# A change to a kernel

A Trainium2 kernel in raw Bass. Each change is traced through the code before it is run; then its result is given, and at the end why.

## The inputs

From the reference program:

~~~python
kernel_name = 'mk_decoder_preln_d1_seqx_r8_495d3c'
~~~

The reference program's inputs, by name, type and shape:

~~~text
x: float32 [4, 256, 256]
ctx_512: float32 [4, 256, 64]
L0_attn_Wqkv: float32 [768, 256]
L0_attn_Wout: float32 [256, 256]
L0_xattn_Wq: float32 [64, 64]
L0_xattn_Wk: float32 [64, 64]
L0_xattn_gamma_raw: float32 []
L0_ffn_gate_w: float32 [256, 64]
L0_ffn_bias: float32 [64]
L0_ffn_w_gate: float32 [64, 256, 96]
L0_ffn_w_up: float32 [64, 256, 96]
L0_ffn_w_down: float32 [64, 96, 256]
L0_ffn_ws_gate: float32 [256, 96]
L0_ffn_ws_up: float32 [256, 96]
L0_ffn_ws_down: float32 [96, 256]
~~~

## The kernel

This version passes the check below. Parts that the changes do not touch are left out, as marked.

~~~python
from contextlib import ExitStack
import numpy as np
import concourse.bass as bass
from concourse import mybir
F32 = mybir.dt.float32
BF16 = mybir.dt.bfloat16
I32 = mybir.dt.int32
ALU = mybir.AluOpType
ACT = mybir.ActivationFunctionType
AX = mybir.AxisListType.X
P = 128
B, S, E = 4, 256, 256
T = B * S
NT = T // P
TPB = S // P
H, D = 16, 16
# ... lines 17 to 19 left out
NE, KE, FF = 64, 6, 96
NG, KG = 8, 4
CAP = 2 * (2 * 128 * KE // NE)
CP = 64
SCALE = 2.5
NP = NE // 2
EPG = 8
PPG = EPG // 2
NSM = NE // EPG
# ... lines 29 to 41 stand in the diff
NEG = -1e30
TERMS_Q = (0, 0, 0, 1, 1, 2)
TERMS_K = (0, 1, 2, 0, 1, 0)
KT = len(TERMS_Q) * D
HPC = P // D
# ... lines 47 to 55 left out
S_UNITS = [("S", 0, 0), ("S", 0, 1), ("S", 1, 0), ("S", 1, 1), ("S", 1, 2), ("S", 1, 3)]
T_UNITS = [("T", 1, 0), ("T", 0, 0), ("T", 0, 1), ("T", 1, 1), ("T", 0, 2), ("T", 0, 3)]
# ... lines 58 to 61 left out
NORMS = []
# ... lines 63 to 77 left out
AREAS["gen"] += [("pos", NG2 - 1)]
AREAS["proj"] += [("sd", 1)]
# ... lines 80 to 86 stand in the diff
        def sb(name, shape, dt=F32):
            return ctx.enter_context(nc.sbuf_tensor(name, shape, dt))
        def pb(name, shape):
            return ctx.enter_context(nc.psum_tensor(name, shape, F32))
        def sem(name):
            return ctx.enter_context(nc.semaphore(name))
        res = sb("res", [P, NT, E])
        rows = sb("rows", [P, NT, ROW])
        x3 = rows[:, :, 0:E]
        meta = rows[:, :, E:ROW].rearrange("p t (e v) -> p t e v", v=2)
        x3T = sb("x3T", [P, 2, T])
        adj = sb("adj", [P, NT, S])
        ring = sb("ring", [P, RA, 2, 2, 2, FF])
        ring_dn = sb("ring_dn", [P, RA, 2, E])
        identf = sb("identf", [P, P])
        identb = sb("identb", [P, P], BF16)
        tri = sb("tri", [P, P], BF16)
        ones = sb("ones", [P, P], BF16)
# ... lines 105 to 110 left out
        keep = sb("keep", [P, 4, NE])
        mv = sb("mv", [P, 3, TPB, 2])
        st6 = sb("st6", [P, TPB, 6])
        rstd = sb("rstd", [P, 3, TPB])
        srs = sb("srs", [P, TPB])
        gam = sb("gam", [P, 4])
# ... lines 117 to 123 stand in the diff
            n = int(np.prod(shape))
            words = n if dt != BF16 else (n + 1) // 2
            a = arena[:, at[phase]:at[phase] + words]
            at[phase] += words
            if dt != F32:
                a = a.bitcast(dt)
            names = "abcde"[:len(shape)]
            if len(shape) > 1:
                a = a.rearrange(f"p ({' '.join(names)}) -> p {' '.join(names)}",
                                **{k: v for k, v in zip(names[1:], shape[1:])})
            return a
        AT = "attention"
        wqkv = cut(AT, 2, 3 * E)
        cosb = cut(AT, S)
        sinb = cut(AT, S)
        xn = cut(AT, 2, TPB, E)
# ... lines 140 to 151 stand in the diff
        kst = [cut(AT, H, S, dt=BF16), kst1, late[:, 1]]
        vaug = cut(AT, 3, TPB, H, 32)
# ... lines 154 to 157 left out
        prob = cut(AT, 6, 1024)
        oT = cut(AT, 4, S)
        otok = cut(AT, TPB, E)
        onT = cut(AT, 2, S)
        rec = cut(AT, TPB, H)
        mix = otok
# ... lines 164 to 168 left out
        MO = "moe"
# ... lines 170 to 184 left out
        selb = cut(MO, 2 * NT - 1, NE, dt=BF16)
        wsel = cut(MO, NT, NE)
        wsum = cut(MO, NT)
        kept = cut(MO, NT, NE)
        goal = cut(MO, NT, NE)
# ... lines 190 to 210 stand in the diff
        fin = cut(MO, NZ, E)
        unit = pb("unit", [P, 2, 1024])
        proj = pb("proj", [P, 1024])
        gen = pb("gen", [P, 512])
        outp = pb("outp", [P, 512])
# ... lines 216 to 222 stand in the diff
        z_zeroed = sem("z_zeroed")
        ring_in = [sem(f"ring_in{i}") for i in range(RP)]
        slots_in = [sem(f"slots_in{i}") for i in range(NX)]
# ... lines 226 to 229 left out
        full = {a: sem(f"{a}_full") for a in AREAS}
        free = {"gen": sem("gen_free"), "proj": sem("proj_free"), "out": sem("out_free"),
                "unit": [sem("unit_free0"), sem("unit_free1")]}
# ... lines 233 to 244 stand in the diff
        index_ready = sem("index_ready")
        xt_full, xt_free, gu_full, act_ready, hid_ready, ht_full, ht_free, y_full, y_free = (
            sem(n) for n in ("xt_full", "xt_free", "gu_full", "act_ready", "hid_ready", "ht_full", "ht_free",
                             "y_full", "y_free"))
        fin_ready = sem("fin_ready")
        def filled(eng, area, name):
            eng.wait_ge(full[area], nth(area, name) + 1)
        def emptied(eng, area, name):
            n = nth(area, name)
            if area == "unit":
                eng.wait_ge(free["unit"][n % 2], n // 2 + 1)
            else:
                eng.wait_ge(free[area], n + 1)
        def unit_free(name):
            return free["unit"][nth("unit", name) % 2]
        def unit_at(name):
# ... lines 261 to 270 stand in the diff
        @block.sync
        def _(sp):
# ... lines 273 to 284 left out
            sp.dma_start(wsgu[:, :, :], ws_gu.rearrange("(c p) n -> p c n", p=P)).then_inc(moe_in, 16)
            sp.dma_start(wsdn[:, :], ws_dn).then_inc(moe_in, 16)
            sp.dma_start(biasb[:, :], bias.to_broadcast((P, NE))).then_inc(moe_in, 16)
# ... lines 288 to 320 stand in the diff
                        zv = z_dram.rearrange("(t p k) n -> t p k n", p=P, k=8)
                        for t in range(NT):
# ... lines 323 to 328 stand in the diff
                    ring_fill(p)
            def slots(g):
                if g >= NX:
                    sp.wait_ge(xt_full, PPG * (g - NX + 1))
                    sp.wait_ge(index_ready, g - NX + 1)
# ... lines 334 to 340 stand in the diff
                slots(g)
            for p in range(RP, NP):
                sp.wait_ge(y_full, p - RP + 1)
                ring_fill(p)
                if p % PPG == 0 and p // PPG < NSM:
                    slots(p // PPG)
            for s in range(NY):
                sp.wait_ge(scattered[s], 16 * (NP // NY))
            zv = z_dram.rearrange("(t p k) n -> t p k n", p=P, k=8)
            ov = out.rearrange("(t p) e -> t p e", p=P)
            def rows_in(i):
                t, cols = PIECES[i]
# ... lines 353 to 363 left out
        def _(pe):
# ... lines 365 to 420 left out
            def t_unit(b, key):
                _, kt, u = key
                claim("unit", (key, b))
                w = S - kt * P
                for j in range(1024 // w):
# ... lines 426 to 437 stand in the diff
                for j in range(4):
                    mm(outp[32 * j:32 * j + 32, c0:c0 + S], vaug[:, b % 3, 0, 4 * hg + j, :],
# ... lines 440 to 455 left out
            def units(n):
                def step(b):
# ... lines 458 to 464 stand in the diff
                        s_unit(b, S_UNITS[n])
                    if b >= 1 and n >= 3:
                        pv(b - 1, n - 3)
                return step
            def last_outputs(b):
# ... lines 470 to 531 left out
            def positions(n):
# ... lines 533 to 538 left out
                for j in range(t1):
                    last = mm(gen[:, t0 * NE:t1 * NE], ones[:, :] if j else tri[:, :], sf[:, (NT - 1 - j + t0) * NE:(NT - 1 - j + t1) * NE], start=(j == 0), stop=(j == t1 - 1))
# ... lines 541 to 559 stand in the diff
                    pe.wait_ge(hid_ready, p - 1)
# ... lines 561 to 565 left out
            def hidden(p):
# ... lines 567 to 569 left out
                nc.tensor.transpose(outp[0:FF, 0:P], hid[:, p % 2, :], identf[:, :]).then_inc(ht_full, 1)
            def down(p):
                pe.wait_ge(ht_free, p + 1)
# ... lines 573 to 580 stand in the diff
                   "D1a": adjacency_turned, "D1b": heads_by_token, "D1d": heads_by_dim, "D1e": project_out,
                   "D3a": transpose_x3, "D3b": router, "Sa": shared_in, "Sc": shared_out, "P": positions, **{f"U{n}": units(n) for n in range(6)}}
# ... lines 583 to 606 left out
        def _(sc):
            steps = [0]
            act_fn = nc.scalar.activation
            def link(ins):
                steps[0] += 1
                ins.then_inc(act_step, 1)
                sc.wait_ge(act_step, steps[0])
# ... lines 614 to 616 left out
            def similarity():
                sc.wait_ge(gamma_in, 16)
                act_fn(gam[:, 1:2], gam[:, 0:1], ACT.Sigmoid).then_inc(gamma_sig, 1)
                for u in range(2):
                    filled(sc, "unit", ("sim", u))
# ... lines 622 to 646 stand in the diff
                    filled(sc, "proj", ("otok", b - 1))
                nc.scalar.copy(oT[:, 2 * half:2 * half + 2, :].rearrange("p g s -> p (g s)"), outp[:, :]).then_inc(free["out"], 1)
            def exponentials(n):
                def step(m):
                    if m == 0:
                        return
                    b = m - 1
                    key = T_UNITS[n]
                    filled(sc, "unit", (key, b))
                    if b == 0 and n == 0:
                        filled(sc, "unit", ("sim", 1))
                    if b >= 1 and n == 0:
                        filled(sc, "out", (1, b - 1))
                    act_fn(prob[:, n, :], unit_at((key, b)), ACT.Exp, scale=D ** -0.5).then_inc(unit_free((key, b)), 1)
                    if n == 5:
                        head_outputs(b, 0)
                return step
            def last_outputs(m):
                if m >= 1:
                    head_outputs(m - 1, 1)
            def output_dims(b):
# ... lines 668 to 673 stand in the diff
                filled(sc, "gen", ("lg", b))
                nc.scalar.copy(logit[:, TPB * b:TPB * b + TPB, :], gen[:, 0:TPB * NE].rearrange("p (t e) -> p t e", t=TPB)).then_inc(free["gen"], 1)
            def scores(n):
# ... lines 677 to 681 left out
                act_fn(score[:, tiles, :], logit[:, tiles, :], ACT.Sigmoid).then_inc(score_ready, 1)
            def shared_silu(n):
# ... lines 684 to 696 stand in the diff
                    sc.wait_ge(gu_full, q + 1)
                    if q >= 2:
                        sc.wait_ge(hid_ready, q - 1)
# ... lines 700 to 708 left out
        def _(gp):
            steps = [0]
            def link(ins):
                steps[0] += 1
                ins.then_inc(pool_step, 1)
                gp.wait_ge(pool_step, steps[0])
            pool = nc.gpsimd
            link(pool.memset(cexp[:, 0:1], -0.5))
            link(pool.memset(identf[:, :], 0.0))
            pool.affine_select(out=identf[:, :], in_=identf[:, :], compare_op=ALU.not_equal, fill=1.0,
# ... lines 719 to 739 stand in the diff
                    end = pool.affine_select(out=sel, in_=sel, compare_op=ALU.not_equal, fill=1.0, base=-16 * j,
                                             pattern=[[-1, H], [0, P]], channel_multiplier=1)
                    if j < 2:
                        link(end)
                end.then_inc(const_ready, 1)
# ... lines 745 to 755 stand in the diff
                link(pool.memset(tri[:, :], 1.0))
                link(pool.affine_select(out=tri[:, :], in_=tri[:, :], compare_op=ALU.is_ge, fill=0.0, base=-1,
                                        pattern=[[1, P]], channel_multiplier=-1))
                link(pool.memset(ones[:, :], 1.0))
# ... lines 760 to 767 stand in the diff
                    return
                gp.wait_ge(shuffled, b)
                pool.tensor_tensor(qks, qks, sinb.unsqueeze(1).broadcast_to((P, 4, S)), ALU.mult).then_inc(sin_done, 1)
            def rope_sum(b):
                if b >= 1:
                    gp.wait_ge(sin_done, b + 1)
                    emptied(gp, "proj", ("qk", b))
                    pool.tensor_tensor(qkc, qkc, qks, ALU.add).then_inc(roped, 1)
# ... lines 776 to 809 stand in the diff
                link(pool.memset(epick, 3 * NEG))
                link(pool.memset(cand[:, :, NE:], 3 * NEG))
                pool.memset(selb[:, 0:NT - 1, :], 0.0).then_inc(pick_ready, 1)
            placements = [(t, k) for t in range(NT) for k in range(KE)]
            def place_rows(n):
                if n and len(placements) == NT * KE:
                    gp.wait_ge(blank_out, 16)
                for _ in range(min(n, len(placements))):
                    t, k = placements.pop(0)
                    gp.wait_ge(place_ready, [t0 <= t < t1 for t0, t1 in GROUPS].index(True) + 1)
# ... lines 820 to 840 stand in the diff
                pool.indirect_dma_start(out=z_dram, out_offset=bass.IndirectOffsetOnAxis(ap=rowi[:, p:p + 1], axis=0),
# ... lines 842 to 847 left out
        def _(ve):
            steps = [0]
            v = nc.vector
            def mark(ins):
                steps[0] += 1
                ins.then_inc(dve_step, 1)
                return steps[0]
            def need(n):
                ve.wait_ge(dve_step, n)
            def link(ins):
                need(mark(ins))
            def adjacency():
                rounds = (TOPA - 1) // 8
                col = (TOPA - 1) % 8
                for t in range(0, NT, 2):
                    ve.wait_ge(sim_ready, t // 4 + 1)
                    last = [0, 0]
                    for r in range(rounds + 1):
# ... lines 866 to 870 left out
                        for i in range(2):
                            if r < rounds:
# ... lines 873 to 879 stand in the diff
                        if i == 0:
                            end = mark(ins)
                    ins.then_inc(adj_row, 1)
# ... lines 883 to 889 left out
            def fill(n):
                for _ in range(n):
                    at_tile[0] = max(at_tile[0], next(filler))
            def stats(kind, b, src):
                k = int(kind[2]) - 1
# ... lines 895 to 932 stand in the diff
                if b >= 1:
                    ve.wait_ge(part2, b)
                pv = proj[:, :].rearrange("p (m s) -> p m s", m=4)
                ins = v.stream_shuffle(qks.rearrange("p m s -> p (m s)"), proj[:, :], [i ^ HPC for i in range(32)])
# ... lines 937 to 940 left out
                v.tensor_tensor(qkc, pv, cosb.unsqueeze(1).broadcast_to((P, 4, S)), ALU.mult).then_inc(free["proj"], 1)
# ... lines 942 to 944 left out
            def rope_sum(b):
# ... lines 946 to 949 left out
                v.tensor_tensor(qkc, qkc, qks, ALU.add).then_inc(roped, 1)
# ... lines 951 to 961 stand in the diff
                    if b >= 2:
                        filled(ve, "unit", (T_UNITS[-1], b - 2))
                    v.tensor_copy(nmT, genb[:, 0:S]).then_inc(free["gen"], 1)
            def maxima(i):
                def step(b):
                    if b == B:
                        return
                    key = S_UNITS[i]
                    _, t, u = key
                    n = P * (t + 1)
                    c = 1024 // n
                    filled(ve, "unit", (key, b))
                    v.tensor_reduce(nmax[:, t, c * u:c * u + c], unit_at((key, b)).rearrange("p (h k) -> p h k", k=n), axis=AX,
                                    op=ALU.max, negate=True).then_inc(unit_free((key, b)), 1)
                return step
# ... lines 977 to 989 left out
                v.tensor_tensor(adj_of(b), adj_of(b), gen[:, :].rearrange("p (t e) -> p t e", t=TPB), ALU.add).then_inc(free["gen"], 1)
# ... lines 991 to 998 left out
            def attention_residual(b):
                filled(ve, "gen", ("att", b))
                v.tensor_tensor(rows_of(b), rows_of(b), gen[:, :].rearrange("p (t e) -> p t e", t=TPB), ALU.add).then_inc(free["gen"], 1)
# ... lines 1002 to 1021 stand in the diff
                done = mark(v.tensor_tensor(sbias[:, ts], score[:, ts], biasb[:, :].unsqueeze(1).broadcast_to((P, nt, NE)), ALU.add))
# ... lines 1023 to 1103 left out
                v.tensor_tensor_scan(fl(rank[:, ts]), fl(keep[:, 0:nt, :]), fl(kept[:, ts]), 0.0, ALU.mult, ALU.add).then_inc(free["gen"], 1)
# ... lines 1105 to 1130 left out
                v.tensor_tensor(r, r, of, ALU.add).then_inc(free["proj"] if n else unit_free(("sd", 0)), 1)
            def slot_meta(g):
                ve.wait_ge(slots_in[g % NX], 32 * (g // NX + 1))
                if g == 0:
                    ve.wait_ge(moe_pads, 1)
# ... lines 1136 to 1149 stand in the diff
                if stage == "G":
                    route_some(b)
# ... lines 1152 to 1160 left out
            for p in range(NP + 3):
                if p < NP:
# ... lines 1163 to 1169 stand in the diff
                    if q >= 2:
                        ve.wait_ge(ht_full, q - 1)
                    v.tensor_tensor(hid[:, q % 2, :], act[:, q % 2, :], unit[:, 1, (q % 2) * 512 + FF:(q % 2) * 512 + 2 * FF], ALU.mult).then_inc(hid_ready, 1)
# ... lines 1173 to 1180 left out
            shared_add(1)
            for i, (t, cols) in enumerate(PIECES):
# ... lines 1183 to 1190 stand in the diff
    ang = np.concatenate([ang, ang], axis=-1).T
    sign = np.where(np.arange(D) % 2 == 0, -1.0, 1.0).astype(np.float32)[:, None]
    cos, sin = np.cos(ang).astype(np.float32), (np.sin(ang) * sign).astype(np.float32)
    return np.repeat(cos, HPC, axis=0), np.repeat(sin, HPC, axis=0)
# ... lines 1195 to 1204 left out
    ins = {
        "x": a(x).reshape(T, E),
        "cosT": cos, "sinT": sin,
        "ctxT": a(ctx_512).reshape(T, DC).T,
        "wxT": _np.stack([a(L0_xattn_Wq).T, a(L0_xattn_Wk).T]),
        "wqkvT": _np.concatenate([w.reshape(HPC, 2, D, E).transpose(1, 2, 0, 3).reshape(E, E) for w in wqk] + [a(L0_attn_Wqkv)[2 * E:]]).T,
# ... lines 1211 to 1229 left out
~~~

## The check

Each version is built for the chip and then run in the instruction-level simulator with its race detector on. The run must end, and the outputs must be finite and agree with the reference within bounds. A version can fail by a data race, a semaphore race, a deadlock, NaN or inf, wrong values, a read of memory that it has not written, or a refusal by the build. The simulator fills memory that was never written with NaN and refuses most reads of bytes that still belong to an earlier tile.

## Change 1, to the kernel above

~~~diff
--- before.py
+++ after.py
@@ -29,13 +29,13 @@
 GROUPS = ((0, 4), (4, 6), (6, 8))
 NG2 = len(GROUPS)
 RA = 8
-RP = 16
+RP = 22
 ROW = 3 * E // 2
 SLOTS = NE * CAP
 FAR = 16384
 NX = 4
 NY = 8
-NZ = 4
+NZ = 8
 PIECES = [(t, slice(0, E)) for t in range(NT - 1)] + [(NT - 1, slice(0, E // 2)), (NT - 1, slice(E // 2, E))]
 WARM = 14
 EPS = 1e-5
@@ -80,7 +80,6 @@
 def nth(area, name):
     return AREAS[area].index(name)
 def decoder_kernel(nc, x, cosT, sinT, ctxT, wxT, wqkvT, woT, gamma, gate_w, bias, w_gu, w_dn, ws_gu, ws_dn, out):
-    qk_dram = nc.dram_tensor("qk_parts", [B, 2, 3, P, TPB * S], BF16, kind="Internal").ap()
     slot_dram = nc.dram_tensor("slot_rows", [SLOTS, ROW], F32, kind="Internal").ap()
     z_dram = nc.dram_tensor("expert_rows", [T * 8, E], F32, kind="Internal").ap()
     with ExitStack() as ctx:
@@ -117,7 +116,10 @@
         blank = sb("blank", [P, ROW])
         zero = blank[:, 0:E]
         cexp = sb("cexp", [P, 2])
-        ARENA = 31680
+        shift = sb("shift", [P, 3, TPB])
+        grow = sb("grow", [P, TPB])
+        nmean = sb("nmean", [P, TPB])
+        ARENA = 31744
         arena = sb("arena", [P, ARENA])
         at = {"attention": 0, "moe": 0}
         def cut(phase, *shape, dt=F32):
@@ -140,12 +142,13 @@
         xnT = cut(AT, 2, 2, S)
         qkc = cut(AT, 4, S)
         qks = cut(AT, 4, S)
-        parts = cut(AT, 3, 4, S, dt=BF16)
+        parts = [cut(AT, 3, 4, S, dt=BF16),
+                 ring_dn[:, RA - 6:].rearrange("p r e n -> p (r e n)")[:, 0:6 * S].bitcast(BF16).rearrange("p (j a s) -> p j a s", j=3, a=4)]
         qst1, kst1 = cut(AT, H, S, dt=BF16), cut(AT, H, S, dt=BF16)
         simS = cut(AT, NT, S)
         work = cut(AT, 2, S)
         wo = cut(AT, 2, E)
-        masks = cut(AT, P, dt=BF16)
+        masks, masksT = cut(AT, P, dt=BF16), cut(AT, P, dt=BF16)
         sel = cut(AT, H, P, dt=BF16)
         late = ring[:, RA - 6:].rearrange("p r e c g f -> p (r e c g f)")[:, 0:H * S].bitcast(BF16).rearrange("p (a h s) -> p a h s", a=2, h=H)
         qst = [cut(AT, H, S, dt=BF16), qst1, late[:, 0]]
@@ -190,21 +193,20 @@
         rank = cut(MO, NT, NE)
         top8 = cut(MO, NT, 8)
         place = cut(MO, NT, 8, dt=I32)
-        assert at["moe"] <= 7680
+        assert at[MO] <= 7680
+        xg = arena[:, 0:NX * PPG * ROW].rearrange("p (x q w) -> p x q w", x=NX, q=PPG)
+        at[MO] = NX * PPG * ROW + PPG * (ROW + 4)
+        base = at[MO]
+        ring2 = cut(MO, RP - RA, 2 * 2 * 2 * FF + 2 * E)
         hsh = cut(MO, T)
         ssh = cut(MO, T)
         rowi = cut(MO, NP, dt=I32)
         wslot = cut(MO, NP)
-        xg = cut(MO, NX, PPG, ROW)
-        xg_flat = arena[:, at[MO] - NX * PPG * ROW:at[MO] + PPG * (ROW + 4)]
         xgT = cut(MO, 2, 2, P)
         act = cut(MO, 2, FF)
         hid = cut(MO, 2, FF)
         hidT = cut(MO, 2, P)
         yrow = cut(MO, NY, E)
-        base = at[MO]
-        ring2 = cut(MO, RP - RA, 2, 2, 2 * FF)
-        ring2_dn = cut(MO, RP - RA, 2, E)
         assert at[MO] <= ARENA
         at[MO] = base
         zin = cut(MO, NZ, KE, E)
@@ -216,7 +218,6 @@
         genb = gen[:, :].bitcast(BF16)
         x_in = [sem(f"x_in{b}") for b in range(B)]
         ctx_in, gamma_in, rope_in, wqkv_in, wo_in, moe_in = (sem(n) for n in ("ctx_in", "gamma_in", "rope_in", "wqkv_in", "wo_in", "moe_in"))
-        parts_out = [[sem(f"parts_out{b}_{j}") for j in range(3)] for b in range(B)]
         stack_in = [sem(f"stack_in{b}") for b in range(B)]
         blank_out = sem("blank_out")
         placed = [sem(f"placed{k}") for k in range(KE)]
@@ -233,12 +234,11 @@
         ident_ready, pads_ready, const_ready, order_ready, pick_ready, moe_pads = (
             sem(n) for n in ("ident_ready", "pads_ready", "const_ready", "order_ready", "pick_ready", "moe_pads"))
         zero_ready = sem("zero_ready")
-        gamma_sig = sem("gamma_sig")
-        var_ready, rstd_ready = sem("var_ready"), sem("rstd_ready")
+        gamma_sig, gamma_ready, vaug_ready = sem("gamma_sig"), sem("gamma_ready"), sem("vaug_ready")
+        var_ready, norm_ready, spread_ready = sem("var_ready"), sem("norm_ready"), sem("spread_ready")
         xn_ready, shuffled, sin_done, roped, part0, rest_ready, part1, part2 = (
             sem(n) for n in ("xn_ready", "shuffled", "sin_done", "roped", "part0", "rest_ready", "part1", "part2"))
-        shift_ready, prob_ready, sim_ready, adj_half, adj_row = (
-            sem(n) for n in ("shift_ready", "prob_ready", "sim_ready", "adj_half", "adj_row"))
+        shift_ready, sim_ready, adj_row = (sem(n) for n in ("shift_ready", "sim_ready", "adj_row"))
         x3_ready = sem("x3_ready")
         score_ready, sel_ready, place_ready = sem("score_ready"), sem("sel_ready"), sem("place_ready")
         sh_act = sem("sh_act")
@@ -261,10 +261,12 @@
             return unit[:, nth("unit", name) % 2, :]
         def gate_up_weights(p):
             s = p % RP
-            return ring[:, s].rearrange("p e c g f -> p e c (g f)") if s < RA else ring2[:, s - RA]
+            if s < RA:
+                return ring[:, s].rearrange("p e c g f -> p e c (g f)")
+            return ring2[:, s - RA, 0:8 * FF].rearrange("p (e c n) -> p e c n", e=2, c=2)
         def down_weights(p):
             s = p % RP
-            return ring_dn[:, s] if s < RA else ring2_dn[:, s - RA]
+            return ring_dn[:, s] if s < RA else ring2[:, s - RA, 8 * FF:].rearrange("p (e n) -> p e n", e=2)
         def probs_at(key):
             return prob[:, T_UNITS.index(key), :]
         block = ctx.enter_context(nc.Block())
@@ -288,33 +290,21 @@
             def ring_fill(p):
                 sp.dma_start(gate_up_weights(p).rearrange("p e c n -> p (e c n)"), w_gu[p]).then_inc(ring_in[p % RP], 16)
                 sp.dma_start(down_weights(p)[0:FF].rearrange("p e n -> p (e n)"), w_dn[p]).then_inc(ring_in[p % RP], 16)
-            def store(b, j):
+            def stack(b, j):
                 sp.wait_ge((part0, part1, part2)[j], b + 1)
-                sp.dma_start(qk_dram[b, :, j].rearrange("a p n -> p a n"), parts[:, j].rearrange("p (a c) s -> p a (c s)", a=2)).then_inc(parts_out[b][j], 16)
-            def load(b, newest):
-                sp.wait_ge(parts_out[b][newest], 16)
                 for a, dst, terms in ((0, qst, TERMS_Q), (1, kst, TERMS_K)):
-                    for n, m in ((0, 3), (3, 2), (5, 1)):
-                        if max(terms[n:n + m]) != newest:
-                            continue
-                        to = dst[b % 3][n * D:(n + m) * D].rearrange("p h s -> p (h s)")
-                        src = qk_dram[b, a].rearrange("j (d h) n -> (j d) (h n)", d=D)
-                        if m > 1 and terms[n] == terms[n + 1]:
-                            src = src[terms[n] * D:(terms[n] + 1) * D].unsqueeze(0).broadcast_to((m, D, H * S))
-                        else:
-                            src = src[terms[n] * D:(terms[n] + m) * D]
-                        sp.dma_start(to, src).then_inc(stack_in[b], 16)
-            later = {("A2d", 1): range(0, 1), ("A2d", 2): range(1, RA - 6), ("D3a", 1): range(RA - 6, RA), ("D3a", 3): range(RA, RP)}
+                    src = parts[b % 2][:, j, 2 * a:2 * a + 2, :].rearrange("p c s -> p (c s)")
+                    for n, term in enumerate(terms):
+                        if term == j:
+                            to = dst[b % 3][n * D:(n + 1) * D].rearrange("p (g c) s -> p g (c s)", c=2)
+                            sp.dma_start(to, src).then_inc(stack_in[b], 16)
+            later = {("A2d", 1): range(0, 1), ("A2d", 2): range(1, RA - 6), ("D3a", 1): range(RA - 6, RA + 5), ("D3a", 3): range(RA + 5, RP)}
             for stage, b in STEPS:
                 if stage == "A2d":
                     if b >= 3:
                         filled(sp, "unit", (T_UNITS[-1], b - 3))
-                    store(b, 0)
-                    store(b, 1)
-                    load(b, 0)
-                    store(b, 2)
-                    load(b, 1)
-                    load(b, 2)
+                    for j in range(3):
+                        stack(b, j)
                     if b == B - 1:
                         sp.wait_ge(zero_ready, 1)
                         sp.dma_start(slot_dram.rearrange("(a p) w -> p a w", p=P), blank[:, :].unsqueeze(1).broadcast_to((P, SLOTS // P, ROW))).then_inc(blank_out, 16)
@@ -323,6 +313,7 @@
                             sp.dma_start(zv[t, :, 0:KE, :], zero[:, :].unsqueeze(1).broadcast_to((P, KE, E))).then_inc(z_zeroed, 16)
                 if (stage, b) == ("D3a", 1):
                     filled(sp, "unit", (T_UNITS[-1], 2))
+                    sp.wait_ge(adj_row, B)
                 if (stage, b) == ("D3a", B - 1):
                     filled(sp, "gen", ("att", B - 1))
                 for p in later.get((stage, b), ()):
@@ -334,7 +325,6 @@
                 for e in range(2):
                     src = slot_dram[g * EPG * CAP:(g + 1) * EPG * CAP].rearrange("(q e s) w -> e s q w", e=2, s=CAP)[e]
                     sp.dma_start(xg[CP * e:CP * e + CAP, g % NX], src).then_inc(slots_in[g % NX], 16)
-            sp.wait_ge(moe_pads, 1)
             for k in range(KE):
                 sp.wait_ge(placed[k], 16 * NT)
             for g in range(NX):
@@ -426,12 +416,13 @@
                     h = 1024 // w * u + j
                     area = unit_at((key, b))[:, j * w:(j + 1) * w]
                     mm(area, kst[b % 3][0:KT, h, kt * P:(kt + 1) * P], qst[b % 3][0:KT, h, kt * P:S], start=True, stop=False)
+                    mm(area[:, 0:P], identb[:, :], masksT, start=False, stop=False)
                     last = mm(area, sel[:, h, :], nmT[:, kt * P:S], start=False, stop=True)
                 last.then_inc(full["unit"], 1)
             def pv(b, hg):
                 key0, key1 = ("T", 0, hg), ("T", 1, hg // 2)
-                order = T_UNITS
-                pe.wait_ge(prob_ready, 6 * b + max(order.index(key0), order.index(key1)) + 1)
+                emptied(pe, "unit", (key0, b))
+                emptied(pe, "unit", (key1, b))
                 if hg % 2 == 0:
                     claim("out", (hg // 2, b))
                 c0 = (hg % 2) * S
@@ -458,7 +449,7 @@
                     if n == 0 and b >= 1:
                         emptied(pe, "gen", ("mT", b - 1))
                     if n == 0 and b < B:
-                        pe.wait_ge(stack_in[b], 16 * 6)
+                        pe.wait_ge(stack_in[b], 16 * 2 * len(TERMS_Q))
                     if b >= 1:
                         t_unit(b - 1, T_UNITS[n])
                     if b < B:
@@ -541,19 +532,22 @@
                 last.then_inc(full["gen"], 1)
             def keep_clock(n):
                 for _ in range(n):
-                    mm(proj[:, 0:448], ones[:, :], selb.rearrange("p t e -> p (t e)")[:, 0:448], start=True, stop=True)
+                    mm(proj[:, 0:384], ones[:, :], ones[:, :].unsqueeze(1).broadcast_to((P, 3, P)), start=True, stop=True)
             def tokens_in(p):
                 g, q = divmod(p, PPG)
-                if p == 0:
-                    pe.wait_ge(moe_pads, 1)
                 if q == 0:
                     pe.wait_ge(slots_in[g % NX], 32 * (g // NX + 1))
                 if p >= 2:
                     pe.wait_ge(xt_free, p - 1)
                 for c in range(2):
-                    last = nc.tensor.transpose(unit[:, 0, (p % 2) * 512 + c * P:(p % 2) * 512 + (c + 1) * P], xg[:, g % NX, q, c * P:(c + 1) * P], identf[:, :])
+                    for e in range(2):
+                        at0 = (p % 2) * 512 + c * P + CP * e
+                        own = slice(CP * e, CP * e + CAP)
+                        last = nc.tensor.transpose(unit[:, 0, at0:at0 + CAP], xg[own, g % NX, q, c * P:(c + 1) * P], identf[own, own])
                 last.then_inc(xt_full, 1)
             def gate_up(p):
+                if p == 0:
+                    pe.wait_ge(moe_pads, 1)
                 pe.wait_ge(xt_free, p + 1)
                 pe.wait_ge(ring_in[p % RP], 32 * (p // RP + 1))
                 if p >= 2:
@@ -573,8 +567,8 @@
                 if p >= 2:
                     pe.wait_ge(y_free, p - 1)
                 for e in range(2):
-                    last = mm(proj[CP * e:CP * e + CP, (p % 2) * 512:(p % 2) * 512 + E], hidT[:, p % 2, CP * e:CP * (e + 1)],
-                              down_weights(p)[:, e, :], start=True, stop=True, tile_position=(0, CP * e))
+                    last = mm(proj[CP * e:CP * e + CP, (p % 2) * 512:(p % 2) * 512 + E], hidT[0:FF, p % 2, CP * e:CP * (e + 1)],
+                              down_weights(p)[0:FF, e, :], start=True, stop=True, tile_position=(0, CP * e))
                 last.then_inc(y_full, 1)
             run = {"X0": lambda b: context_projection(0), "X1": lambda b: context_projection(1), "X2": lambda b: similarity(),
                    "A1b": transpose_norm, "A1c": project_qk, "A1d": project_v, "MT": shifts_turned, "ME": last_outputs,
@@ -622,25 +616,45 @@
                     nc.scalar.copy(simS[:, 4 * u:4 * u + 4, :].rearrange("p t s -> p (t s)"), unit[:, u, :]).then_inc(sim_ready, 1)
                     act_fn(adj[:, 4 * u:4 * u + 4, :].rearrange("p t s -> p (t s)"), unit[:, u, :], ACT.Sigmoid,
                            scale=1.0 / (HC * (DC // HC) ** 0.5)).then_inc(free["unit"][u], 1)
+            def spread(dst, src, kind, b):
+                k = int(kind[2]) - 1
+                sc.wait_ge(norm_ready, NORMS.index((kind, b)) + 1)
+                for t in range(TPB):
+                    ins = act_fn(dst[:, t, :], src[:, t, :], ACT.Identity, bias=shift[:, k, t:t + 1], scale=rstd[:, k, t:t + 1])
+                return ins
+            def rows_of(b):
+                return res[:, TPB * b:TPB * b + TPB, :]
+            def norm1(b):
+                if b >= 2:
+                    filled(sc, "gen", ("xnT", b - 2))
+                spread(xn[:, b % 2], rows_of(b), "ln1", b).then_inc(xn_ready, 1)
+            def mixing(b):
+                if b == 0:
+                    sc.wait_ge(gamma_ready, 1)
+                sc.wait_ge(norm_ready, NORMS.index(("ln2", b)) + 1)
+                for t in range(TPB):
+                    ins = act_fn(mix[:, t, :], adj[:, TPB * b + t, :], ACT.Identity, bias=shift[:, 1, t:t + 1], scale=gam[:, 3:4])
+                ins.then_inc(spread_ready, 1)
+            def moe_input(b):
+                spread(x3[:, TPB * b:TPB * b + TPB, :], rows_of(b), "ln3", b).then_inc(x3_ready, 1)
             def norm_dims(b):
                 filled(sc, "gen", ("xnT", b))
                 nc.scalar.copy(xnT[:, b % 2].rearrange("p c s -> p (c s)"), gen[:, :]).then_inc(free["gen"], 1)
             def values(b):
                 filled(sc, "gen", ("v", b))
                 if b == 0:
-                    sc.wait_ge(pads_ready, 2)
+                    sc.wait_ge(vaug_ready, 1)
                 if b >= 3:
                     filled(sc, "out", (1, b - 3))
                 nc.scalar.copy(vaug[:, b % 3, :, :, 0:D], gen[:, :].rearrange("p (t h d) -> p t h d", t=TPB, h=H)).then_inc(free["gen"], 1)
             def first_part(b):
                 sc.wait_ge(roped, b + 1)
-                if b >= 1:
-                    for j in range(3):
-                        sc.wait_ge(parts_out[b - 1][j], 16)
-                nc.scalar.copy(parts[:, 0], qkc).then_inc(part0, 1)
+                if b >= 2:
+                    sc.wait_ge(stack_in[b - 2], 16 * 2 * len(TERMS_Q))
+                nc.scalar.copy(parts[b % 2][:, 0], qkc).then_inc(part0, 1)
             def second_part(b):
                 sc.wait_ge(rest_ready, b + 1)
-                nc.scalar.copy(parts[:, 1], qkc).then_inc(part1, 1)
+                nc.scalar.copy(parts[b % 2][:, 1], qkc).then_inc(part1, 1)
             def head_outputs(b, half):
                 filled(sc, "out", (half, b))
                 if b >= 1:
@@ -668,6 +682,7 @@
                 filled(sc, "gen", ("onT", b))
                 nc.scalar.copy(onT.rearrange("p c s -> p (c s)"), gen[:, :]).then_inc(free["gen"], 1)
             def x3_dims(b):
+                moe_input(b)
                 filled(sc, "gen", ("x3T", b))
                 nc.scalar.copy(x3T[:, :, b * S:(b + 1) * S], gen[:, :].rearrange("p (c s) -> p c s", c=2)).then_inc(free["gen"], 1)
             def logits(b):
@@ -684,13 +699,12 @@
                 filled(sc, "unit", ("sg", n))
                 act_fn(ssh[0:FF, n * 512:(n + 1) * 512], unit_at(("sg", n))[0:FF, 0:512], ACT.Silu).then_inc(sh_act, 1)
             run = {"X0": lambda b: copy_ctx("QT", cq), "X1": lambda b: copy_ctx("KT", ck), "X2": lambda b: similarity(),
-                   "A1b": norm_dims, "A1d": values, "A2b": first_part, "A2d": second_part, "ME": last_outputs,
+                   "A1a": norm1, "D2": mixing, "A1b": norm_dims, "A1d": values, "A2b": first_part, "A2d": second_part, "ME": last_outputs,
                    "D1d": output_dims, "D3a": x3_dims, "D3b": logits, "R": scores, "Sa": shared_silu, **{f"U{n}": exponentials(n) for n in range(6)}}
             for stage, b in STEPS:
                 if stage in run:
                     run[stage](b)
             shared_silu(1)
-            sc.wait_ge(moe_pads, 1)
             for p in range(NP + 3):
                 if 0 <= p - 1 < NP:
                     q = p - 1
@@ -719,21 +733,30 @@
                                base=0, pattern=[[-1, P]], channel_multiplier=1).then_inc(ident_ready, 1)
             gp.wait_ge(ident_ready, 1)
             def inverse_root(kind, b):
-                gp.wait_ge(var_ready, NORMS.index((kind, b)) + 1)
-                if NORMS.index((kind, b)):
-                    gp.wait_ge(rstd_ready, NORMS.index((kind, b)))
+                n = NORMS.index((kind, b))
                 k = int(kind[2]) - 1
+                gp.wait_ge(var_ready, n + 1)
+                if b >= 1:
+                    gp.wait_ge({"ln1": xn_ready, "ln2": spread_ready, "ln3": x3_ready}[kind], b)
+                pool.tensor_scalar(nmean[:, :], mv[:, k, :, 0], -1.0, None, ALU.mult)
                 link(pool.tensor_scalar(srs[:, :], mv[:, k, :, 1], EPS, None, ALU.add))
-                end = pool.tensor_tensor(rstd[:, k, :], srs[:, :], cexp[:, 0:1].broadcast_to((P, TPB)), ALU.pow)
+                link(pool.tensor_tensor(rstd[:, k, :], srs[:, :], cexp[:, 0:1].broadcast_to((P, TPB)), ALU.pow))
                 if kind == "ln2":
-                    link(end)
-                    end = pool.tensor_scalar(rstd[:, k, :], rstd[:, k, :], gam[:, 2:3], None, ALU.mult)
-                end.then_inc(rstd_ready, 1)
+                    link(pool.tensor_scalar(rstd[:, k, :], rstd[:, k, :], gam[:, 2:3], None, ALU.mult))
+                    link(pool.tensor_scalar(grow[:, :], rstd[:, k, :], 1.0, None, ALU.add))
+                pool.tensor_tensor(shift[:, k, :], nmean[:, :], rstd[:, k, :], ALU.mult).then_inc(norm_ready, 1)
+                gp.wait_ge(norm_ready, n + 1)
             def constants():
+                link(pool.memset(vaug.rearrange("p a t h d -> p (a t h d)"), 0.0))
+                pool.memset(vaug[:, :, :, :, D:D + 1].rearrange("p a t h o -> p (a t h) o"), 1.0).then_inc(vaug_ready, 1)
+                gp.wait_ge(vaug_ready, 1)
                 link(pool.tensor_copy(identb[:, :], identf[:, :]))
                 link(pool.memset(masks, 0.0))
                 link(pool.affine_select(out=masks, in_=masks, compare_op=ALU.is_ge, fill=NEG, base=0,
                                         pattern=[[-1, P]], channel_multiplier=1))
+                link(pool.memset(masksT, 0.0))
+                link(pool.affine_select(out=masksT, in_=masksT, compare_op=ALU.is_ge, fill=NEG, base=0,
+                                        pattern=[[1, P]], channel_multiplier=-1))
                 link(pool.memset(nmp, 0.0))
                 link(pool.memset(sel, 0.0))
                 for j in range(3):
@@ -745,11 +768,8 @@
             def gamma_constants():
                 gp.wait_ge(gamma_sig, 1)
                 link(pool.tensor_scalar(gam[:, 2:3], gam[:, 1:2], -1.0, 1.0, ALU.mult, ALU.add))
-                link(pool.tensor_scalar(gam[:, 3:4], gam[:, 1:2], 0.5, None, ALU.mult))
-                for u in range(2):
-                    emptied(gp, "unit", ("sim", u))
-                    half = adj[:, 4 * u:4 * u + 4, :].rearrange("p t s -> p (t s)")
-                    pool.tensor_scalar(half, half, gam[:, 3:4], None, ALU.mult).then_inc(adj_half, 1)
+                pool.tensor_scalar(gam[:, 3:4], gam[:, 1:2], 0.5, None, ALU.mult).then_inc(gamma_ready, 1)
+                gp.wait_ge(gamma_ready, 1)
                 link(pool.memset(blank[:, :], 0.0))
                 pool.memset(blank[:, E:ROW].rearrange("p (e v) -> p e v", v=2)[:, :, 1], float(FAR)).then_inc(zero_ready, 1)
             def moe_constants():
@@ -760,8 +780,7 @@
                 link(pool.iota(ebase[:, :], pattern=[[-CAP, NE]], base=FAR, channel_multiplier=0, allow_small_or_imprecise_dtypes=True))
                 link(pool.iota(tok8[:, :], pattern=[[8 * P, NT]], base=-1, channel_multiplier=8, allow_small_or_imprecise_dtypes=True))
                 link(pool.memset(keep[:, :, :], 1.0))
-                link(pool.memset(keep[:, :, 0:1], 0.0))
-                pool.memset(ring_dn[FF:P].rearrange("p a e n -> p (a e n)"), 0.0).then_inc(order_ready, 1)
+                pool.memset(keep[:, :, 0:1], 0.0).then_inc(order_ready, 1)
                 gp.wait_ge(order_ready, 1)
             def times_sin(b):
                 if b == 0:
@@ -776,34 +795,18 @@
             def first_rest(b):
                 if b >= 1:
                     gp.wait_ge(part0, b + 1)
-                    pool.tensor_tensor(qkc, qkc, parts[:, 0], ALU.subtract).then_inc(rest_ready, 1)
+                    pool.tensor_tensor(qkc, qkc, parts[b % 2][:, 0], ALU.subtract).then_inc(rest_ready, 1)
             def third_part(b):
                 if b >= 1:
                     gp.wait_ge(part1, b + 1)
-                    pool.tensor_tensor(parts[:, 2], qkc, parts[:, 1], ALU.subtract).then_inc(part2, 1)
+                    pool.tensor_tensor(parts[b % 2][:, 2], qkc, parts[b % 2][:, 1], ALU.subtract).then_inc(part2, 1)
                 if b == 1:
                     gamma_constants()
                 if b == 2:
                     moe_constants()
-            def norm1(b):
-                inverse_root("ln1", b)
-                if b == 0:
-                    constants()
-            def causal(n):
-                def step(m):
-                    if m == 0:
-                        return
-                    key = T_UNITS[n]
-                    emptied(gp, "unit", (key, m - 1))
-                    w = S - key[1] * P
-                    v = prob[:, n, :].rearrange("p (h q) -> p h q", q=w)[:, :, 0:P]
-                    pool.affine_select(out=v, in_=v, compare_op=ALU.is_ge, fill=0.0, base=0,
-                                       pattern=[[0, 1024 // w], [1, P]], channel_multiplier=-1).then_inc(prob_ready, 1)
-                return step
             def routing_constants(_):
                 filled(gp, "gen", ("v", B - 1))
-                for j in range(3):
-                    gp.wait_ge(parts_out[B - 1][j], 16)
+                gp.wait_ge(stack_in[B - 1], 16 * 2 * len(TERMS_Q))
                 filled(gp, "unit", (T_UNITS[-1], 1))
                 link(pool.memset(gsum, NEG))
                 link(pool.memset(gpick, NEG))
@@ -820,21 +823,19 @@
                     pool.indirect_dma_start(out=slot_dram, out_offset=bass.IndirectOffsetOnAxis(ap=place[:, t, k:k + 1], axis=0),
                                             in_=rows[:, t, :], in_offset=None, bounds_check=SLOTS - 1,
                                             oob_is_err=False).then_inc(placed[k], 16)
-            run = {"V": routing_constants, "Z": place_rows, "A1a": norm1, "A2a": times_sin, "A2b": rope_sum, "A2c": first_rest, "A2d": third_part,
-                   "D1e": lambda b: inverse_root("ln2", b), "D2": lambda b: inverse_root("ln3", b), **{f"U{n}": causal(n) for n in range(6)}}
+            run = {"V": routing_constants, "Z": place_rows, "A1a": lambda b: inverse_root("ln1", b), "A2a": times_sin, "A2b": rope_sum, "A2c": first_rest, "A2d": third_part,
+                   "D1e": lambda b: inverse_root("ln2", b), "D2": lambda b: inverse_root("ln3", b)}
             for stage, b in STEPS:
+                if (stage, b) == ("A1b", 0):
+                    constants()
                 if stage in run:
                     run[stage](b)
             place_rows(NT * KE - TPB * KE - (NT * KE - len(placements)))
             gp.wait_ge(x3_ready, B)
-            emptied(gp, "gen", ("onT", B - 1))
             filled(gp, "gen", ("att", B - 1))
-            link(pool.memset(hidT, 0.0))
+            link(pool.memset(xgT, 0.0))
             link(pool.memset(rowi, FAR))
-            link(pool.memset(wslot, 0.0))
-            link(pool.memset(ring2_dn[FF:P].rearrange("p a e n -> p (a e n)"), 0.0))
-            link(pool.memset(xg[32:64, :, :, 0:E], 0.0))
-            pool.memset(xg[96:128, :, :, 0:E], 0.0).then_inc(moe_pads, 1)
+            pool.memset(wslot, 0.0).then_inc(moe_pads, 1)
             place_rows(TPB * KE)
             def scatter(p):
                 gp.wait_ge(y_free, p + 1)
@@ -873,7 +874,7 @@
                                 need(last[i])
                                 last[i] = mark(v.match_replace(work[:, i, :], best[:, i, :], simS[:, t + i, :] if r == 0 else work[:, i, :], NEG))
                                 yield t
-                    ve.wait_ge(adj_half, t // 4 + 1)
+                    emptied(ve, "unit", ("sim", t // 4))
                     for i in range(2):
                         need(last[i])
                         ins = v.scalar_tensor_tensor(adj[:, t + i, :], simS[:, t + i, :], best[:, i, col:col + 1], adj[:, t + i, :], ALU.is_ge, ALU.mult)
@@ -895,38 +896,25 @@
                 if NORMS.index((kind, b)):
                     ve.wait_ge(var_ready, NORMS.index((kind, b)))
                 ends = [mark(v.bn_stats(st6[:, t, :], src[:, t, :])) for t in range(TPB)]
+                if kind == "ln1" and b:
+                    ve.wait_ge(xn_ready, b)
+                if kind == "ln3" and b:
+                    ve.wait_ge(x3_ready, b)
                 for t in range(TPB):
                     need(ends[t])
                     ins = v.bn_aggr(mv[:, k, t, :], st6[:, t, :])
                 ins.then_inc(var_ready, 1)
-            def normalise(dst, src, kind, b):
-                k = int(kind[2]) - 1
-                ve.wait_ge(rstd_ready, NORMS.index((kind, b)) + 1)
-                for t in range(TPB):
-                    ins = v.tensor_scalar(dst[:, t, :], src[:, t, :], mv[:, k, t, 0:1], rstd[:, k, t:t + 1], ALU.subtract, ALU.mult)
-                return ins
             def pads():
                 v.memset(ctxs[DC:P, :], 0.0)
                 v.memset(wx[DC:P, :, :], 0.0)
                 v.memset(wx[0:DC, :, DC:P], 0.0).then_inc(pads_ready, 1)
-            def value_pads():
-                link(v.memset(vaug.rearrange("p a t h d -> p (a t h d)"), 0.0))
-                v.memset(vaug[:, :, :, :, D:D + 1].rearrange("p a t h o -> p (a t h) o"), 1.0).then_inc(pads_ready, 1)
             def rows_of(b):
                 return res[:, TPB * b:TPB * b + TPB, :]
             def adj_of(b):
                 return adj[:, TPB * b:TPB * b + TPB, :]
             def norm1_stats(b):
                 ve.wait_ge(x_in[b], 16)
-                if b >= 1:
-                    ve.wait_ge(xn_ready, b)
                 stats("ln1", b, rows_of(b))
-            def norm1(b):
-                if b >= 2:
-                    filled(ve, "gen", ("xnT", b - 2))
-                normalise(xn[:, b % 2], rows_of(b), "ln1", b).then_inc(xn_ready, 1)
-                if b == 0:
-                    value_pads()
             def rope_products(b):
                 filled(ve, "proj", ("qk", b))
                 ve.wait_ge(rope_in, 32)
@@ -951,11 +939,11 @@
             def first_rest(b):
                 if b == 0:
                     ve.wait_ge(part0, 1)
-                    v.tensor_tensor(qkc, qkc, parts[:, 0], ALU.subtract).then_inc(rest_ready, 1)
+                    v.tensor_tensor(qkc, qkc, parts[0][:, 0], ALU.subtract).then_inc(rest_ready, 1)
             def third_part(b):
                 if b == 0:
                     ve.wait_ge(part1, 1)
-                    v.tensor_tensor(parts[:, 2], qkc, parts[:, 1], ALU.subtract).then_inc(part2, 1)
+                    v.tensor_tensor(parts[0][:, 2], qkc, parts[0][:, 1], ALU.subtract).then_inc(part2, 1)
             def shifts_turned(b):
                 if b >= 1:
                     filled(ve, "gen", ("mT", b - 1))
@@ -1002,20 +990,20 @@
                 emptied(ve, "gen", ("att", b))
                 stats("ln2", b, rows_of(b))
             def mixing(b):
-                link(normalise(mix, rows_of(b), "ln2", b))
-                link(v.tensor_tensor(mix, mix, adj_of(b), ALU.add))
-                link(v.tensor_tensor(rows_of(b), rows_of(b), mix, ALU.add))
+                ve.wait_ge(norm_ready, NORMS.index(("ln2", b)) + 1)
+                ve.wait_ge(spread_ready, b + 1)
+                for t in range(TPB):
+                    r = res[:, TPB * b + t, :]
+                    end = mark(v.scalar_tensor_tensor(r, r, grow[:, t:t + 1], mix[:, t, :], ALU.mult, ALU.add))
+                need(end)
                 stats("ln3", b, rows_of(b))
-            def moe_input(b):
-                normalise(x3[:, TPB * b:TPB * b + TPB, :], rows_of(b), "ln3", b).then_inc(x3_ready, 1)
             def routing(n):
                 t0, t1 = GROUPS[n]
                 nt = t1 - t0
                 ts = slice(t0, t1)
                 gs = slice(t0 * NG, t1 * NG)
                 if n == 0:
-                    for j in range(3):
-                        ve.wait_ge(parts_out[B - 1][j], 16)
+                    ve.wait_ge(stack_in[B - 1], 16 * 2 * len(TERMS_Q))
                     filled(ve, "gen", ("v", B - 1))
                     ve.wait_ge(pick_ready, 1)
                 ve.wait_ge(score_ready, n + 1)
@@ -1136,14 +1124,14 @@
                 cols = slice(PPG * g, PPG * (g + 1))
                 for e in range(2):
                     first = (g % NX) * PPG * ROW + E + 2 * (EPG * g + e)
-                    some = xg_flat[CP * e:CP * e + CAP, first:first + PPG * (ROW + 4)].rearrange("p (q w) -> p q w", q=PPG)
+                    some = arena[CP * e:CP * e + CAP, first:first + PPG * (ROW + 4)].rearrange("p (q w) -> p q w", q=PPG)
                     v.tensor_copy(wslot[CP * e:CP * e + CAP, cols], some[:, :, 0])
                     ins = v.tensor_copy(rowi[CP * e:CP * e + CAP, cols], some[:, :, 1])
                 ins.then_inc(index_ready, 1)
             pads()
-            run = {"A1a": norm1_stats, "A1b": norm1, "A2a": rope_products, "A2b": rope_sum, "A2c": first_rest, "A2d": third_part,
+            run = {"A1a": norm1_stats, "A2a": rope_products, "A2b": rope_sum, "A2c": first_rest, "A2d": third_part,
                    "MT": shifts_turned, "MS": shift_parts, "D1a": add_transposed, "D1c": head_average, "D1e": attention_residual,
-                   "D2": mixing, "D3a": moe_input, "R": route_next, "Sb": shared_hidden, "Sd": shared_add, **{f"U{n}": maxima(n) for n in range(6)}}
+                   "D2": mixing, "R": route_next, "Sb": shared_hidden, "Sd": shared_add, **{f"U{n}": maxima(n) for n in range(6)}}
             for stage, b in STEPS:
                 if stage == "F":
                     fill(b)
@@ -1163,7 +1151,10 @@
                     ve.wait_ge(xt_full, p + 1)
                     if p >= 2:
                         ve.wait_ge(gu_full, p - 1)
-                    v.tensor_copy(xgT[:, p % 2], unit[:, 0, (p % 2) * 512:(p % 2) * 512 + E].rearrange("p (c s) -> p c s", c=2)).then_inc(xt_free, 1)
+                    if p == 0:
+                        ve.wait_ge(moe_pads, 1)
+                    v.tensor_copy(xgT[:, p % 2].rearrange("p c (e s) -> p (c e) s", e=2)[:, :, 0:CAP],
+                                  unit[:, 0, (p % 2) * 512:(p % 2) * 512 + E].rearrange("p (a s) -> p a s", a=4)[:, :, 0:CAP]).then_inc(xt_free, 1)
                 if 0 <= p - 1 < NP:
                     q = p - 1
                     ve.wait_ge(act_ready, q + 1)
@@ -1183,8 +1174,13 @@
                 ve.wait_ge(z_in[i % NZ], 16 * (i // NZ + 1))
                 if i >= NZ:
                     ve.wait_ge(out_done[i % NZ], 16 * (i // NZ))
-                link(v.reduce_sum(fin[:, i % NZ, cols], zin[:, i % NZ, :, cols].rearrange("p k e -> p e k"), axis=AX))
-                v.tensor_tensor(fin[:, i % NZ, cols], fin[:, i % NZ, cols], res[:, t, cols], ALU.add).then_inc(fin_ready, 1)
+                z = zin[:, i % NZ]
+                half = mark(v.tensor_tensor(z[:, 0:3, cols], z[:, 0:3, cols], z[:, 3:6, cols], ALU.add))
+                need(half)
+                pair = mark(v.tensor_tensor(z[:, 0, cols], z[:, 0, cols], z[:, 1, cols], ALU.add))
+                rest = mark(v.tensor_tensor(z[:, 2, cols], z[:, 2, cols], res[:, t, cols], ALU.add))
+                need(rest)
+                v.tensor_tensor(fin[:, i % NZ, cols], z[:, 0, cols], z[:, 2, cols], ALU.add).then_inc(fin_ready, 1)
 def rope_tables():
     inv = 1.0 / np.float32(10000.0) ** (np.arange(0, D, 2, dtype=np.float32) / np.float32(D))
     ang = np.outer(np.arange(S, dtype=np.float32), inv.astype(np.float32)).astype(np.float32)
~~~

### Trace

1. The hunks, in order.
- Constants: `RP` 16→22, `NZ` 4→8.
- `qk_dram` dropped. New tiles `shift`, `grow`, `nmean`. `ARENA` 31680→31744.
- `parts` becomes two buffers, the second in `ring_dn` slots 2 to 4. `masksT` added.
- MoE arena: `xg` moves to word 0, `ring2` holds both weights, `hsh`/`ssh` move later.
- Semaphores: `parts_out`, `rstd_ready`, `prob_ready`, `adj_half` go; `gamma_ready`, `vaug_ready`, `norm_ready`, `spread_ready` come.
- SP: `store`/`load` become `stack`; `later` is re-cut; the `adj_row` wait is added and the `moe_pads` wait removed.
- PE: mask matmul, `pv` waits, `keep_clock` operand, split transposes in `tokens_in`, `down` on `0:FF`.
- ACT: takes over the ln1 and ln3 normalisations and, in `mixing`, the shift of ln2.
- GpSimd: `inverse_root` rewritten, `causal` removed, memsets changed.
- DVE: statistics waits, `mixing`, the `xgT` copy, the final sum.

2. Arena. `xg` takes 4·4·384 = 6144 words. Adding 4·388 = 1552 gives `base` = 7696. `ring2` is 14·1280 = 17920, ending at 25616. `hsh`, `ssh` end at 27664, `rowi`/`wslot` at 27728, `xgT` at 28240, `act`/`hid` at 28624, `hidT` at 28880, `yrow` at 30928. That is below 31744. The `zin`/`fin` overlay ends at 7696+12288+2048 = 22032. Attention gains only the 64 words of `masksT`, exactly the growth of `ARENA`. Some standalone tiles are left out, so the whole SBUF total cannot be formed.

3. `stack(b, j)`. Is the DMA count right? `TERMS_Q` has three 0s, two 1s, one 2, and `TERMS_K` the same counts, so there are 12 DMAs and 192 increments. PE waits `16 * 2 * len(TERMS_Q)` = 192. The old view `"j (d h) n -> (j d) (h n)"` put partition d·8+h into row d, block h; the new `"p (g c) s -> p g (c s)"` does the same with g = h. Values agree.

4. `parts[1]` against ring fills. Batches 1 and 3 use it. Slots 2 to 12 are filled at `("D3a", 1)` after `filled(sp, "unit", (T_UNITS[-1], 2))`. PE issues that unit in `units(5)` with b = 3, after `units(0)` waited for `stack_in[3]`, so the stack DMAs of batch 3 have finished. `ring2` 0 to 4 covers words 7696 to 14096: `qst1`, `kst1`, `simS`, part of `work`. `sp.wait_ge(adj_row, B)` needs 4, and `adjacency` increments it once per t in 0, 2, 4, 6, so the last two are free too.

5. Normalisation. Does `grow` get overwritten while DVE still reads it? GpSimd writes it for ln2 b after `var_ready`, which DVE raises after `need(end)` of `mixing(b-1)`. Ordered. `shift` and `rstd` wait for `xn_ready`, `spread_ready` or `x3_ready`. The algebra r·(1+rstd') + adj·γ/2 − mean·rstd' equals the old sum.

6. Mask. `masksT` keeps 0 where q − k ≥ 0 and else −1e30; with `identb` as stationary it is added to the diagonal block. `exp` then gives 0 there. `pv` waits on the unit's release, which `act_fn(prob...)` raises on completion, so `prob` is written before PE reads it.

7. `tokens_in` splits each transpose into partitions 0:48 and 64:112, so two row positions write the same 512-word bank of `unit` back to back. The Trainium skill's PSUM page says two TensorE writes from different row tiles of one tiling mode into one bank × quadrant collide. Whether these run as separate row tiles depends on how the builder places a 48-row operand, which is not printed; a possible fault, not a certain one.

8. `xgT` padding. Columns 48:64 of each half come from `pool.memset(xgT, 0.0)`; DVE waits `moe_pads` at p = 0 and so does `gate_up`. `xgT` lies in `prob`, and `filled(gp, "gen", ("att", B - 1))` follows the last `pv`. Sound. Where `Sa` stands relative to the last `pv`, which matters for `ssh` in `prob`, is left out.

9. The constant `RP` in loops that the diff does not touch. SP's tail is `for g in range(NX): slots(g)`, then `for p in range(RP, NP)` with `ring_fill(p)` and `if p % PPG == 0 and p // PPG < NSM: slots(p // PPG)`. `NX` = 4, `PPG` = 4, `NP` = 32, `NSM` = 8.
With `RP` = 16, trips 16, 20, 24, 28 loaded groups 4, 5, 6, 7. With `RP` = 22, p runs 22 to 31, and only 24 and 28 divide by 4: groups 6 and 7. Does anything else load groups 4 and 5? The first loop gives only 0 to 3, and between it and the tail nothing is left out. So no call exists.

10. The reader. PE at p = 16 has g = 4, q = 0 and does `pe.wait_ge(slots_in[0], 32 * (4 // 4 + 1))` = 64. `slots_in[0]` is raised by group 0 (two DMAs, 32) and would be raised again only by group 4. It stays at 32.
SP meanwhile: p = 22 needs `y_full` ≥ 1; p = 24 needs `xt_full` ≥ 4·3 = 12 and `index_ready` ≥ 3, both met by pairs 0 to 15; p = 28 needs `xt_full` ≥ 16, also met. p = 31 needs `y_full` ≥ 10. SP then waits for `scattered[s]` at 16·4 = 64, which needs all 32 pairs.
DVE in `slot_meta(4)` needs the same 64. PE, DVE and SP never advance.

11. The final sum: `half` is needed before `pair` and `rest`, and `need(rest)` follows both on one queue. `NZ` = 8 with nine pieces reuses slot 0 once, behind `out_done`. Nothing arises there.

12. Weighing: the missing loads of slot groups 4 and 5 stop the kernel on every schedule at pair 16. The row-tile bank conflict of step 7 would come earlier but is only possible. The forecast is a hang, with PE waiting on `slots_in[0]` for 64.

Verdict before the run: it deadlocks (chance of passing: 3 in 100).

### Result

The version failed with a data race.

~~~text
PsumBankConflict: PSUM bank conflict (core 0): PE WRITE(unit) and the earlier PE WRITE(unit) both use PSUM bank 0, partitions 0-31, and nothing orders them: the earlier instruction is PE instruction #1009 and engine PE is only synchronized with PE instructions through #994. PSUM collision: two Tensor Engine matmuls from different row tiles (stationary operands at SBUF partitions 0 and 64, tiling mode 64x128) write the same PSUM bank quadrant (partitions 0-127 and 0-127) without ordering. The PE array runs different row tiles of one tiling mode concurrently; on trn2 this is NRT error 1004 (PSUM_COLLISION) at 4 or more fp32 columns per matmul and silently wrong sums at 1-2 columns.
Prior Instruction I-1508 :  PE Matmult wait:S[slots_in0]>=32 out=[dt.float32@unit_set:[[2048, 128], [1, 48]]] in=[dt.float32@identf_set:[[128, 48], [1, 48]], dt.float32@arena_set:[[31744, 48], [1, 128]]] start_tensor_calc=True stop_tensor_calc=True is_transpose=True tile_size=(64, 128) tile_position=(0, 0) 
Current Instruction I-1509 :  PE Matmult out=[dt.float32@unit_set+64:[[2048, 128], [1, 48]]] in=[dt.float32@identf_set+8256:[[128, 48], [1, 48]], dt.float32@arena_set+2031616:[[31744, 48], [1, 128]]] start_tensor_calc=True stop_tensor_calc=True is_transpose=True tile_size=(64, 128) tile_position=(64, 0) 
~~~

## Trying a fix

Step 7: I-1508 and I-1509 are its two `tokens_in` transposes, stationary rows at 0 and 64, both in bank 0. PE needs a completion wait between the row tiles; this keeps double buffering. The hang of steps 9 and 10, groups 4 and 5 never loaded, is mended too.

~~~diff
--- before.py
+++ after.py
@@ -248,4 +248,5 @@
                              "y_full", "y_free"))
         fin_ready = sem("fin_ready")
+        xt_half = sem("xt_half")
         def filled(eng, area, name):
             eng.wait_ge(full[area], nth(area, name) + 1)
@@ -330,7 +331,8 @@
             for g in range(NX):
                 slots(g)
-            for p in range(RP, NP):
-                sp.wait_ge(y_full, p - RP + 1)
-                ring_fill(p)
+            for p in range(NX * PPG, NP):
+                if p >= RP:
+                    sp.wait_ge(y_full, p - RP + 1)
+                    ring_fill(p)
                 if p % PPG == 0 and p // PPG < NSM:
                     slots(p // PPG)
@@ -540,8 +542,11 @@
                 if p >= 2:
                     pe.wait_ge(xt_free, p - 1)
-                for c in range(2):
-                    for e in range(2):
+                for e in range(2):
+                    if e == 1:
+                        last.then_inc(xt_half, 1)
+                        pe.wait_ge(xt_half, p + 1)
+                    own = slice(CP * e, CP * e + CAP)
+                    for c in range(2):
                         at0 = (p % 2) * 512 + c * P + CP * e
-                        own = slice(CP * e, CP * e + CAP)
                         last = nc.tensor.transpose(unit[:, 0, at0:at0 + CAP], xg[own, g % NX, q, c * P:(c + 1) * P], identf[own, own])
                 last.then_inc(xt_full, 1)
~~~

Both transposes of row tile 0 complete before row tile 64 writes their bank; pairs p and p + 1 use different banks, and p + 2 waits for the copy of p through `xt_free`. The SP loop now calls `slots(4)` to `slots(7)` at 16, 20, 24 and 28, and refills the ring from 22. One semaphore is added. The remaining risk is a fault in the expert phase or final sum that the early stop hid. Chance of passing: 77 in 100.

The patched version passed the check.

The run confirms that the two edits together pass the check; neither hunk was run alone, and the patched version was not run on a chip. The `xt_half` wait cures the conflict and keeps the split transposes. It gives up any overlap of the two row tiles within a pair. One 128-partition transpose per `c`, as before the change, would also leave a single row tile; it would read the pad rows of `xg`, which the change no longer clears.

## Why change 1 failed

The rule is on the Trainium skill's PSUM page: different row tiles of one tiling mode must not write one bank × quadrant at the same time, and software has to order them. Issue order on TensorE is not enough. Before the change, one transpose per `c` took all 128 partitions with the whole of `identf`, so there was one row tile.

A chip would be harmed too: the PSUM page measured error 1004 on trn2 for such writes at 4 or more fp32 columns, and here there are 48.

The second fault, read from the code and not reached by the run, has its own rule: a loop that serves two resources must start early enough for both. With `RP` = 16, the tail began at `NX * PPG` = 16, the first pair of group 4, so every later group got its `slots` call. Raising `RP` to 22 skipped two of them.

The trace in hindsight. Step 7 reached the fault, then called it "a possible fault, not a certain one" because tile placement was supposedly not printed. The operands were printed: `xg[own, ...]` with `identf[own, own]`. The Trainium skill's TensorE page says the row tile must match the operands' start partition, here 0 and 64. 48 rows from partition 64 cannot be the tile at row 0, and no wait stands inside the `e` loop.

Step 12 therefore ranked it below a hang that could be met only at pair 16, while this conflict stands at p = 0.

The hang of steps 9 and 10 holds on recount, but no run showed it, since the failing run stopped earlier. The patched version does not have it: its loop starts at `NX * PPG`.

To carry over. When a change splits a TensorE transpose or matmul by input partitions, take each row tile from the operands' start partitions, and check whether writes from different row tiles reach one PSUM bank × quadrant with no wait between them. When it changes a constant, recount every loop that the constant bounds.
